# A change to a kernel

A Trainium2 kernel in raw Bass. Each change is traced through the code before it is run; then its result is given, and at the end why.

## The inputs

From the reference program:

~~~python
kernel_name = 'mk_xattn_ffn_d2_seqx_r8_1a2919'
~~~

The reference program's inputs, by name, type and shape:

~~~text
x: float32 [8, 128, 128]
ctx_1024: float32 [8, 120, 128]
mask_BxS2_bk0: bool [8, 120]
L0_xattn_Wv: float32 [8, 8]
L0_xattn_Wk: float32 [8, 8]
L0_xattn_Wq: float32 [8, 8]
L0_xattn_Wo: float32 [128, 128]
L0_xattn_bo: float32 [128]
L0_ffn_shared_up: float32 [2, 64, 128]
L0_ffn_shared_down: float32 [2, 128, 64]
L0_ffn_routed_up: float32 [16, 64, 128]
L0_ffn_routed_down: float32 [16, 128, 64]
L0_ffn_router_w: float32 [16, 128]
L1_xattn_Wq: float32 [128, 128]
L1_xattn_bq: float32 [128]
L1_xattn_Wk: float32 [128, 128]
L1_xattn_bk: float32 [128]
L1_xattn_Wv: float32 [128, 128]
L1_xattn_bv: float32 [128]
L1_xattn_Wo: float32 [128, 128]
L1_xattn_bo: float32 [128]
L1_ffn_q_node_w: float32 [15, 128]
L1_ffn_q_node_b: float32 [15]
L1_ffn_q_w1: float32 [16, 128, 64]
L1_ffn_q_b1: float32 [16, 64]
L1_ffn_q_w2: float32 [16, 64, 128]
L1_ffn_q_b2: float32 [16, 128]
L1_ffn_k_node_w: float32 [15, 128]
L1_ffn_k_node_b: float32 [15]
L1_ffn_k_w1: float32 [16, 128, 64]
L1_ffn_k_b1: float32 [16, 64]
L1_ffn_k_w2: float32 [16, 64, 128]
L1_ffn_k_b2: float32 [16, 128]
L1_ffn_v_node_w: float32 [15, 128]
L1_ffn_v_node_b: float32 [15]
L1_ffn_v_w1: float32 [16, 128, 64]
L1_ffn_v_b1: float32 [16, 64]
L1_ffn_v_w2: float32 [16, 64, 128]
L1_ffn_v_b2: float32 [16, 128]
~~~

## The kernel

This version passes the check below. Parts that the changes do not touch are left out, as marked.

~~~python
from contextlib import ExitStack
import concourse.bass as bass
from concourse import mybir
F32 = mybir.dt.float32
F32R = mybir.dt.float32r
F16 = mybir.dt.float16
BF16 = mybir.dt.bfloat16
U8 = mybir.dt.uint8
ALU = mybir.AluOpType
ACT = mybir.ActivationFunctionType
AX = mybir.AxisListType
B, T, D = 8, 128, 128
S2 = 120
HEADS, HD = 16, 8
BLOCKS, TILES = 4, 4
HALF = B // 2
NT = HALF * T
NK = HALF * S2
UNITS = B * TILES
VCOLS = 3 * HD + 1
EXPERTS, TOPK, PAIRS = 16, 4, 9
NETS, LEAVES, NODES, CHUNKS = 3, 16, 15, 8
UPB = NETS * CHUNKS
SEL = 64
EPS = 1e-5
SCALE = float(D) ** -0.5
NEG = -1e9
RING, LAG = 4, 2
CUTS, CUT = 6, 512
CUTS0, CUT0 = 3, 384
BIG = 2.0 ** 100
NORMS = ((0, 0), (0, 1), (1, 0), (1, 1), (2, 0), (3, 0), (2, 1), (3, 1))
C_ID, C_SX, C_BX, C_SK, C_BK, C_PART, C_LEAF, C_END = 0, 128, 129, 130, 131, 132, 135, 151
V_BK, V_BV, V_BQ, V_END = 0, 1, 2, 3
R_BO0, R_BO1, R_NB, R_END = 0, 128, 256, 256 + NETS * NODES
def build(nc: bass.Bass, x, ctx, ctxT, mask, consts, gsel, blockw, woT, up0, down0, router,
          attnw, cols, rows, w1, w2, nodew, leafb, out):
    stack = ExitStack()
    with stack:
        def sb(name, shape, dt=F32):
            return stack.enter_context(nc.sbuf_tensor(name, shape, dt))
        def sem(name):
            return stack.enter_context(nc.semaphore(name))
        bank = [stack.enter_context(nc.psum_tensor(f"bank{i}", [128, 512], F32)) for i in range(8)]
        TA, OUT = bank[0], bank[1]
        SC, SCT = (bank[2], bank[4]), (bank[3], bank[5])
        SIDE0, OTURN = bank[6], bank[7]
        UP, GATE, ACC = (bank[4], bank[5]), (bank[6], bank[3]), bank[7]
        FUP, FACC = bank[4:7], (bank[7], bank[3])
        TURN, SIDE, MIX = bank[0], bank[1], bank[2]
# ... lines 51 to 59 left out
        staged = sb("staged", [128, UPB * 128])
# ... lines 61 to 70 left out
        w2h, w2l = sb("w2h", [128, UPB * 128], F32R), sb("w2l", [128, UPB * 128], F32R)
# ... lines 72 to 87 left out
        acth, actl = ring[:, 0:RING, :], ring[:, RING:2 * RING, :]
# ... lines 89 to 107 left out
        rest = sb("rest", [T, HALF, EXPERTS])
        gate = sb("gate", [T, HALF, EXPERTS])
        gres = sb("gres", [T, HALF, EXPERTS])
        gparts = sb("gparts", [T, HALF, 3, EXPERTS], BF16)
        gT = sb("gT", [48, 2, NT], BF16)
        shared = sb("shared", [128, 8 * NT])
        gelu = shared[:, 0:2 * NT].rearrange("p (i t) -> p i t", i=2)
        gated = shared[:, 2 * NT:4 * NT].rearrange("p (i t) -> p i t", i=2)
        gsel_f32 = shared[0:48, 0:2 * NT].rearrange("p (c m) -> p c m", c=PAIRS - 1)
        maskf, kT1, vT1, cB = (shared[:, i * B * S2:(i + 1) * B * S2] for i in range(4))
        qkvT = shared[:, 0:NETS * NT].rearrange("p (n t) -> p n t", n=NETS)
        vnat = shared[:, NETS * NT:(NETS + 1) * NT].rearrange("p (b d) -> p b d", b=HALF)
        yT = sb("yT", [D, NT])
        mscale = sb("mscale", [128, B * S2])
# ... lines 122 to 145 left out
        s_w0, s_w1, s_w2 = sem("w0_loaded"), sem("w1_loaded"), sem("w2_loaded")
# ... lines 147 to 157 left out
        s_hi0, s_lo0, s_hi1, s_lo1, s_hi2, s_lo2 = (
            sem("w0_hi"), sem("w0_lo"), sem("w1_hi"), sem("w1_lo"), sem("w2_hi"), sem("w2_lo"))
# ... lines 160 to 163 left out
        s_up, s_gb, s_ge, s_ga, s_ah, s_al, s_dn = (
            sem("moe_up"), sem("gate_spread"), sem("gelu"), sem("gated"), sem("act_hi"), sem("act_lo"), sem("moe_down"))
# ... lines 166 to 177 left out
        def out_bank(b):
            return TA if b == B - 1 else OTURN
        block = stack.enter_context(nc.Block())
        @block.sync
        def _(sp):
# ... lines 183 to 186 left out
            sp.dma_start(ctx_sb[:, :, :], ctx.rearrange("b s d -> s b d")).then_inc(s_ctx, 16)
            sp.dma_start(staged[:, UP0], up0).then_inc(s_w0, 16)
            sp.dma_start(staged[:, DOWN0], down0).then_inc(s_w0, 16)
            sp.wait_ge(s_lo0, 2 * CUTS0)
            sp.dma_start(staged[:, :], w1).then_inc(s_w1, 16)
            sp.wait_ge(s_lo1, CUTS)
            sp.dma_start(staged[:, :], w2).then_inc(s_w2, 16)
            for b in range(B):
                sp.wait_ge(s_out, b + 1)
# ... lines 196 to 198 left out
        def _(pool):
            def reciprocal_deviation(k):
                pool.wait_ge(s_mv, k + 1)
                pool.tensor_scalar(vareps[:, k, :], meanvar[:, k, :, 1], EPS, None, ALU.add).then_inc(s_ve, 1)
                pool.wait_ge(s_ve, k + 1)
                pool.tensor_tensor(rstd[:, k, :], vareps[:, k, :], minushalf[:, :], ALU.pow).then_inc(s_rstd, 1)
            def prob_lo(n):
                pool.wait_ge(s_ph, n + 1)
                if n >= 3:
                    pool.wait_ge(s_pv, n - 2)
                pool.tensor_tensor(probl[:, n % 3, :], probT[:, n % 3, :], probh[:, n % 3, :], ALU.subtract).then_inc(s_pl, 1)
            def xlo(k):
                pool.wait_ge(s_xh, k + 1)
                pool.tensor_tensor(xl[:, k % 2, :], xnT[:, :], xh[:, k % 2, :].bitcast(F32), ALU.subtract).then_inc(s_xl, 1)
            def moe_lo(m):
                pool.wait_ge(s_ah, m + 1)
                if m >= RING:
                    pool.wait_ge(s_dn, m - RING + 1)
                src = gated if m % PAIRS else gelu
                pool.tensor_tensor(actl[:, m % RING, :], src[:, m % 2, :], acth[:, m % RING, :].bitcast(F32), ALU.subtract
                                   ).then_inc(s_al, 1)
            pool.memset(minushalf[:, :], -0.5).then_inc(s_memset, 1)
            pool.memset(vparts[:, :, :, 3 * HD:VCOLS], 1.0).then_inc(s_memset, 1)
            pool.memset(selrow[:, :, 3, :, :], 0.0).then_inc(s_selzero, 1)
            pool.wait_ge(s_memset, 1)
            reciprocal_deviation(0)
            pool.wait_ge(s_early, 16 * 4)
            pool.tensor_copy(idb[:, :], ident).then_inc(s_idb, 1)
            reciprocal_deviation(1)
            for n in range(UNITS):
                prob_lo(n)
                if n == 0:
                    pool.wait_ge(s_x, 16)
                    pool.wait_ge(s_mid, 16 * 6)
                    pool.tensor_tensor(xres[:, :, :], x0[:, :, :], rows_sb[:, None, R_BO0:R_BO0 + D].broadcast_to([T, B, D]),
                                       ALU.add).then_inc(s_xbo, 1)
                    pool.tensor_copy(gsel_sb[:, :, :], gsel_f32).then_inc(s_gsel, 1)
                if 4 <= n < 4 + 2 * CUTS0:
                    k = n - 4
                    lo, hi = (up0l, down0l)[k // CUTS0], (up0h, down0h)[k // CUTS0]
                    c = slice(k % CUTS0 * CUT0, (k % CUTS0 + 1) * CUT0)
                    pool.wait_ge(s_hi0, k + 1)
                    pool.tensor_tensor(lo[:, c], staged[:, k * CUT0:(k + 1) * CUT0], hi[:, c].bitcast(F32), ALU.subtract
                                       ).then_inc(s_lo0, 1)
                if 15 <= n < 15 + CUTS:
                    k = n - 15
                    pool.wait_ge(s_hi1, k + 1)
                    c = slice(k * CUT, (k + 1) * CUT)
                    pool.tensor_tensor(w1l[:, c], staged[:, c], w1h[:, c].bitcast(F32), ALU.subtract).then_inc(s_lo1, 1)
                if n == 22:
                    reciprocal_deviation(2)
                if n == 27:
                    xlo(0)
            for m in range(PAIRS):
                moe_lo(m)
                if m == 2:
                    reciprocal_deviation(3)
                if m == 4:
                    xlo(1)
            for m in range(PAIRS, 2 * PAIRS):
                moe_lo(m)
                if m == PAIRS + 1:
                    reciprocal_deviation(4)
            reciprocal_deviation(5)
            xlo(2)
            reciprocal_deviation(6)
            reciprocal_deviation(7)
            xlo(3)
        @block.scalar
        def _(act):
# ... lines 269 to 277 left out
            def sign_x(b):
                act.wait_ge(s_xraw, b + 1)
                if b:
                    act.wait_ge(s_xst, b)
                act.activation(usplit[:, 0, :], TA[:, :], ACT.Identity, scale=c_sb[:, C_SX:C_SX + 1]).then_inc(s_xsign, 1)
            def sign_k(b):
                act.wait_ge(s_kraw, b + 1)
                if b:
                    act.wait_ge(s_kst, b)
                act.activation(usplit[:, 1, 0:BLOCKS * S2], TA[:, 0:BLOCKS * S2], ACT.Identity, scale=c_sb[:, C_SK:C_SK + 1]
                               ).then_inc(s_ksign, 1)
            def value_part(k):
                act.wait_ge(s_ctx, 16)
                if k:
                    act.wait_ge(s_vp, 2)
                src = ctx_sb if k == 0 else shared[0:S2, 4 * NT:6 * NT].rearrange("s (b d) -> s b d", b=B)
                act.activation(vparts[:, :, :, k * HD:(k + 1) * HD].rearrange("s b h e -> s (b h) e"),
                               src[:, :, :].rearrange("s b (h e) -> s (b h) e", e=HD), ACT.Copy).then_inc(s_vp, 1)
            def exp_unit(n):
                act.wait_ge(s_sT, n + 1)
                if n >= 3:
                    act.wait_ge(s_pl, n - 2)
                act.activation(probT[:, n % 3, :], SCT[n % 2][0:S2, :], ACT.Exp, scale=SCALE).then_inc(s_p, 1)
            def prob_hi(n):
                act.wait_ge(s_p, n + 1)
                if n >= 3:
                    act.wait_ge(s_pv, n - 2)
                act.activation(probh[:, n % 3, :], probT[:, n % 3, :], ACT.Copy).then_inc(s_ph, 1)
            def turn_out(b):
                act.wait_ge(s_onp, b + 1)
                if b:
                    act.wait_ge(s_y0, b)
                act.activation(onT[:, :], out_bank(b)[:, 0:T], ACT.Copy).then_inc(s_onT, 1)
            def context_product(i):
                act.wait_ge(s_ck, i + 1)
                if i == 0:
                    act.wait_ge(s_gsel, 1)
                    act.wait_ge(s_vp, 4)
                dst, bias = [(kT1, V_BK), (vT1, V_BV), (aK, None), (cB, None)][i // 2]
                h = i % 2
                kw = {} if bias is None else {"bias": cols_sb[:, bias:bias + 1]}
                act.activation(dst[:, h * NK:(h + 1) * NK], SIDE0[:, 0:NK], ACT.Identity, **kw).then_inc(s_ckr, 1)
            def split_x(k):
                q = (0, 1, 3, 5)[k]
                act.wait_ge(s_xnT, q + 1)
                if k >= 2:
                    act.wait_ge(s_up, PAIRS * (k - 1))
                act.activation(xh[:, k % 2, :], xnT[:, :], ACT.Copy).then_inc(s_xh, 1)
            def exp_logits(h):
                act.wait_ge(s_lsh, h + 1)
                act.activation(lexp[:, :, :], lshift[:, :, :], ACT.Exp).then_inc(s_lex, 1)
            def w0_hi(k):
                if k == 0:
                    act.wait_ge(s_w0, 32)
                hi, c = (up0h, down0h)[k // CUTS0], slice(k % CUTS0 * CUT0, (k % CUTS0 + 1) * CUT0)
                act.activation(hi[:, c], staged[:, k * CUT0:(k + 1) * CUT0], ACT.Copy).then_inc(s_hi0, 1)
            def w1_hi(k):
                if k == 0:
                    act.wait_ge(s_w1, 16)
                c = slice(k * CUT, (k + 1) * CUT)
                act.activation(w1h[:, c], staged[:, c], ACT.Copy).then_inc(s_hi1, 1)
            sign_x(0)
            sign_k(0)
            value_part(0)
            value_part(1)
            for n in range(UNITS):
                b, p = divmod(n, TILES)
                if p == 0 and b >= 2:
# ... lines 346 to 350 left out
                if p == 1 and b + 1 < B:
                    sign_k(b + 1)
                if 2 <= n < 2 + 2 * CUTS0:
                    w0_hi(n - 2)
                if 14 <= n < 14 + CUTS:
                    w1_hi(n - 14)
                if 4 <= n < 12:
                    context_product(n - 4)
                if n == 26:
                    split_x(0)
                if n == 28:
                    exp_logits(0)
            turn_out(B - 2)
            def moe_hi(m):
                if m % PAIRS:
                    act.wait_ge(s_ga, m - m // PAIRS)
                else:
                    act.wait_ge(s_ge, m + 1)
                if m >= RING:
                    act.wait_ge(s_dn, m - RING + 1)
                src = gated if m % PAIRS else gelu
                act.activation(acth[:, m % RING, :], src[:, m % 2, :], ACT.Copy).then_inc(s_ah, 1)
            def moe_gelu(m):
                act.wait_ge(s_up, m + 1)
                if m == 0:
                    act.wait_ge(s_lb, 10)
                if m >= 2:
                    act.wait_ge(s_al, m - 1)
                act.activation(gelu[:, m % 2, :], UP[m % 2][:, :], ACT.Gelu).then_inc(s_ge, 1)
            def take_y(h):
                act.wait_ge(s_dn, PAIRS * (h + 1))
                if h:
                    act.wait_ge(s_yb, h)
                act.activation(yT[:, :], ACC[:, :], ACT.Copy).then_inc(s_yT, 1)
            def w2_hi(k):
                if k == 0:
                    act.wait_ge(s_w2, 16)
                c = slice(k * CUT, (k + 1) * CUT)
                act.activation(w2h[:, c], staged[:, c], ACT.Copy).then_inc(s_hi2, 1)
            def attn1_exp(h):
                act.wait_ge(s_am, 4 * h + 3)
                if h:
                    act.wait_ge(s_apT, h)
                for i in range(HALF):
                    act.activation(aexp[:, i, 0:S2], sc2[:, i * S2:(i + 1) * S2], ACT.Exp, bias=amax[:, i:i + 1],
                                   accum_out=asum[:, i:i + 1]).then_inc(s_ae, 1)
            def attn1_pT(h):
                act.wait_ge(s_apT, h + 1)
                if h:
                    act.wait_ge(s_av, h)
                act.activation(apT[0:S2, :, :].rearrange("p b t -> p (b t)"), TURN[0:S2, :], ACT.Copy).then_inc(s_aT, 1)
            def ffn_hi(m):
                act.wait_ge(s_fu, m + 1)
                if m >= RING:
                    act.wait_ge(s_fd, m - RING + 1)
                act.activation(acth[:, m % RING, :], FUP[m % 3][:, :], ACT.Relu).then_inc(s_fh, 1)
            def take_net(j):
                act.wait_ge(s_net, j + 1)
                if j == 3:
                    act.wait_ge(s_ds, 1)
                if j == 5:
                    act.wait_ge(s_vb, 1)
                act.activation(qkvT[:, j % 3, :], FACC[j % 2][:, :], ACT.Copy).then_inc(s_qkv, 1)
            def self_exp(h):
                act.wait_ge(s_dm, 2 * h + 2)
                for i in range(HALF):
                    act.activation(aexp[:, i, :], SIDE[:, i * T:(i + 1) * T], ACT.Exp, scale=SCALE, bias=amax[:, i:i + 1],
                                   accum_out=asum[:, i:i + 1]).then_inc(s_de, 1)
            def self_pT(h):
                act.wait_ge(s_dpT, h + 1)
                if h:
                    act.wait_ge(s_do, h)
                act.activation(apT[:, :, :].rearrange("p b t -> p (b t)"), TURN[:, :], ACT.Copy).then_inc(s_dT, 1)
            for c in range(PAIRS):
                moe_gelu(c)
                if c:
                    moe_hi(c - 1)
                if c == 1:
                    turn_out(B - 1)
                if c == 5:
                    split_x(1)
                if c == 7:
                    exp_logits(1)
            moe_hi(PAIRS - 1)
            for c in range(PAIRS):
                m = PAIRS + c
                moe_gelu(m)
                if c:
                    moe_hi(m - 1)
                if c == 1:
                    take_y(0)
                if c == 6:
                    attn1_exp(0)
            moe_hi(2 * PAIRS - 1)
            for k in range(CUTS):
                w2_hi(k)
            take_y(1)
            attn1_pT(0)
            split_x(2)
            for k in range(UPB):
                ffn_hi(k)
                if k >= CHUNKS and k % CHUNKS == 4:
                    take_net(k // CHUNKS - 1)
                if k == 9:
# ... lines 455 to 474 left out
        def _(dve):
            def ln_stats(k):
                l, h = NORMS[k]
                dve.wait_ge(*[(s_x, 16), (s_x1, HALF * (h + 1)), (s_x2, h + 1), (s_x3, HALF * (h + 1))][l])
                for i in range(HALF):
                    dve.bn_stats(stats[:, i, :], xs[l][:, HALF * h + i, :]).then_inc(s_stats, 1)
                dve.wait_ge(s_stats, HALF * (k + 1))
                for i in range(HALF):
                    last = dve.bn_aggr(meanvar[:, k, i, :], stats[:, i, :])
                last.then_inc(s_mv, 1)
            def normalize(k):
                l, h = NORMS[k]
                dve.wait_ge(s_rstd, k + 1)
                if k > 2:
                    dve.wait_ge(s_tp, k - 2)
                for i in range(HALF):
                    dve.tensor_scalar(xn[:, i, :], xs[l][:, HALF * h + i, :], meanvar[:, k, i, 0:1], rstd[:, k, i:i + 1],
                                      ALU.subtract, ALU.mult).then_inc(s_xn, 1)
            def take_xnT(q):
                dve.wait_ge(s_tp, q + 1)
                if q:
                    dve.wait_ge(*[(s_lg, 1), (s_lg, 2), (s_as, 1), (s_ns, 1), (s_as, 2)][q - 1])
                if q in (1, 2, 4):
                    dve.wait_ge(s_xl, {1: 1, 2: 2, 4: 3}[q])
                dve.tensor_copy(xnT[:, :], (SIDE0 if q == 0 else TURN)[:, :]).then_inc(s_xnT, 1)
# ... lines 500 to 507 left out
            def stack_x(b):
                dve.wait_ge(s_xsign, b + 1)
                if b >= 2:
                    dve.wait_ge(s_sT, 4 * b - 4)
                dve.scalar_tensor_tensor(xst[:, b % 2, :, :].rearrange("p j t -> p (j t)"), TA[:, :],
                                         c_sb[:, C_BX:C_BX + 1], usplit[:, 0, :].bitcast(F32), ALU.mult, ALU.add
                                         ).then_inc(s_xst, 1)
# ... lines 515 to 530 left out
            def max_unit(n):
                dve.wait_ge(s_sc, n + 1)
                if n >= 4:
                    dve.wait_ge(s_sT, n - 3)
                dve.tensor_reduce(negmax[:, n % 4, :], SC[n % 2][:, 0:BLOCKS * S2].rearrange("t (j k) -> t j k", k=S2),
                                  AX.X, ALU.max, negate=True).then_inc(s_nm, 1)
            def normalize_out(b):
                O = OUT[:, 0:HEADS * VCOLS].rearrange("t (h v) -> t h v", v=VCOLS)
                dve.wait_ge(s_pv, TILES * (b + 1))
                dve.reciprocal(rden[:, :], O[:, :, 3 * HD]).then_inc(s_rd, 1)
                dve.tensor_reduce(osum[:, :].rearrange("t (h e) -> t h e", e=HD),
                                  O[:, :, 0:3 * HD].rearrange("t h (s e) -> t h e s", s=3), AX.X, ALU.add).then_inc(s_rd, 1)
                dve.wait_ge(s_rd, 2 * b + 2)
                if b:
                    dve.wait_ge(s_onp, b)
                dve.tensor_tensor(onorm[:, :].rearrange("t (h e) -> t h e", e=HD), osum[:, :].rearrange("t (h e) -> t h e", e=HD),
                                  rden[:, :, None].broadcast_to([T, HEADS, HD]), ALU.mult).then_inc(s_on, 1)
            def add_x1(b):
                dve.wait_ge(s_y0, b + 1)
                dve.wait_ge(s_xbo, 1)
                dve.tensor_tensor(xres[:, b, :], out_bank(b)[:, D:2 * D], xres[:, b, :], ALU.add).then_inc(s_x1, 1)
            def mask_scale():
                dve.wait_ge(s_mid, 16 * 6)
                dve.wait_ge(s_gsel, 1)
                dve.tensor_scalar(mscale[:, :], mask_u8[:, :], SCALE, None, ALU.mult).then_inc(s_mk, 1)
            def mask_negative():
                dve.tensor_scalar(mneg, mask_u8[:, :], -NEG, NEG, ALU.mult, ALU.add).then_inc(s_mk, 1)
            def mask_bias_scale():
                dve.wait_ge(s_ckr, 8)
                dve.wait_ge(s_mk, 2)
                dve.tensor_tensor(cmask[:, :], cB, mscale[:, :], ALU.mult).then_inc(s_mk, 1)
            def mask_bias_add():
                dve.wait_ge(s_mk, 3)
                dve.tensor_tensor(cmask[:, :], cmask[:, :], mneg, ALU.add).then_inc(s_mk, 1)
            def take_vo(h):
                dve.wait_ge(s_ck, 9 + h)
                dve.tensor_tensor(vo[:, HALF * h:HALF * (h + 1), :], SIDE0[0:S2, :].rearrange("s (b d) -> s b d", d=D),
                                  rows_sb[0:S2, None, R_BO1:R_BO1 + D].broadcast_to([S2, HALF, D]), ALU.add).then_inc(s_vo, 1)
            def gate_start(h):
                L = (SIDE0 if h == 0 else MIX)[:, 0:HALF * EXPERTS].rearrange("t (b e) -> t b e", e=EXPERTS)
                dve.wait_ge(s_lg, h + 1)
                dve.tensor_reduce(lmax[:, :], L, AX.X, ALU.max).then_inc(s_gstep, 1)
                dve.wait_ge(s_gstep, 17 * h + 1)
                if h:
                    dve.wait_ge(s_lex, h)
                dve.tensor_tensor(lshift[:, :, :], L, lmax[:, :, None].broadcast_to([T, HALF, EXPERTS]), ALU.subtract
                                  ).then_inc(s_lsh, 1)
            def gate_step(h, step):
                g0 = 17 * h
                if step == 0:
                    softmax_sum(h, g0)
                if step == 1:
                    four_largest(g0)
                if step == 2:
                    gate_off_top(g0)
                if step == 3:
                    gate_in_parts(h, g0)
# ... lines 588 to 595 left out
            def four_largest(g0):
                dve.wait_ge(s_gstep, g0 + 4)
                for i in range(HALF):
                    dve.max(top8[:, i, :], probs[:, i, :]).then_inc(s_gstep, 1)
                dve.wait_ge(s_gstep, g0 + 8)
                dve.memset(top8[:, :, TOPK:8], -1.0).then_inc(s_gstep, 1)
            def gate_off_top(g0):
                dve.wait_ge(s_gstep, g0 + 9)
                for i in range(HALF):
                    dve.match_replace(rest[:, i, :], top8[:, i, :], probs[:, i, :], 0.0).then_inc(s_gstep, 1)
                dve.wait_ge(s_gstep, g0 + 13)
                dve.tensor_tensor(gate[:, :, :], probs[:, :, :], rest[:, :, :], ALU.subtract).then_inc(s_gstep, 1)
            def gate_in_parts(h, g0):
                dve.wait_ge(s_gstep, g0 + 14)
# ... lines 610 to 612 left out
                dve.wait_ge(s_gstep, g0 + 15)
                dve.tensor_tensor(gres[:, :, :], gate[:, :, :], gparts[:, :, 0, :], ALU.subtract).then_inc(s_gstep, 1)
                dve.wait_ge(s_gstep, g0 + 16)
                dve.tensor_copy(gparts[:, :, 1, :], gres[:, :, :]).then_inc(s_gstep, 1)
                dve.wait_ge(s_gstep, g0 + 17)
                dve.tensor_tensor(gparts[:, :, 2, :], gres[:, :, :], gparts[:, :, 1, :], ALU.subtract).then_inc(s_gp, 1)
            def take_gateT(h):
                dve.wait_ge(s_gTp, h + 1)
                dve.tensor_copy(gT[:, h, :], (SIDE0 if h == 0 else MIX)[0:48, :].bitcast(BF16)[:, 0:NT]).then_inc(s_gT, 1)
            def moe_gated(m):
                r = m - m // PAIRS - 1
                dve.wait_ge(s_ge, m + 1)
                dve.wait_ge(s_gb, r + 1)
                if m >= 2:
                    dve.wait_ge(s_al, m - 1)
                dve.tensor_tensor(gated[:, m % 2, :], gelu[:, m % 2, :], GATE[r % 2][:, :], ALU.mult).then_inc(s_ga, 1)
            def add_x2(h):
                dve.wait_ge(s_yb, h + 1)
                half = xres[:, HALF * h:HALF * (h + 1), :].rearrange("t b d -> t (b d)")
                dve.tensor_tensor(half, TURN[:, :], half, ALU.add).then_inc(s_x2, 1)
            def attn1_mask(h):
                dve.wait_ge(s_as, h + 1)
                dve.wait_ge(s_mk, 4)
                dve.tensor_tensor(sc1, SIDE[:, 0:NK], mscale[:, h * NK:(h + 1) * NK], ALU.mult).then_inc(s_am, 1)
                dve.wait_ge(s_am, 4 * h + 1)
                if h:
                    dve.wait_ge(s_ae, HALF * h)
                dve.tensor_tensor(sc2[:, :], sc1, cmask[:, h * NK:(h + 1) * NK], ALU.add).then_inc(s_am, 1)
                dve.wait_ge(s_am, 4 * h + 2)
                dve.tensor_reduce(amax[:, :], sc2[:, :].rearrange("t (b k) -> t b k", k=S2), AX.X, ALU.max, negate=True
                                  ).then_inc(s_am, 1)
            def add_x3(h):
                dve.wait_ge(s_ae, HALF * (h + 1))
                dve.reciprocal(arec[:, :], asum[:, :]).then_inc(s_am, 1)
                dve.wait_ge(s_am, 4 * h + 4)
                dve.wait_ge(s_av, h + 1)
                for i in range(HALF):
                    b = HALF * h + i
                    dve.scalar_tensor_tensor(xres[:, b, :], MIX[:, i * T:(i + 1) * T], arec[:, i:i + 1], xres[:, b, :],
                                             ALU.mult, ALU.add).then_inc(s_x3, 1)
            def leaf_part(k):
                if k == 0:
# ... lines 655 to 657 left out
                src = sres[:, :, :] if k else leafb_sb[:, :, :]
                dve.tensor_copy(spart[:, k, :, :], src).then_inc(s_lb, 1)
                dve.wait_ge(s_lb, 2 * k + 1)
                dve.tensor_tensor(spart[:, 2, :, :] if k else sres[:, :, :], src, spart[:, k, :, :], ALU.subtract).then_inc(s_lb, 1)
            def leaf_merge(k):
                part = spart[:, k, :, :].rearrange("p a n -> p (a n)")
# ... lines 664 to 666 left out
                if k == 0:
                    dve.tensor_scalar(merged, part, take, None, ALU.mult).then_inc(s_lb, 1)
                else:
                    dve.scalar_tensor_tensor(merged, part, take, merged, ALU.mult, ALU.add).then_inc(s_lb, 1)
            def leaf_down():
                dve.wait_ge(s_lb, 7)
                dve.tensor_copy(ldown[:, :, :], scomb[:, :, 64:192]).then_inc(s_lb, 1)
            def leaf_up(a):
                dve.tensor_tensor(lup[:, a, :, :], scomb[:, a, None, 0:64].broadcast_to([128, LEAVES, 64]),
                                  c_sb[:, C_LEAF:C_LEAF + LEAVES, None].broadcast_to([128, LEAVES, 64]), ALU.mult
                                  ).then_inc(s_lb, 1)
            def w2_lo(k):
                dve.wait_ge(s_hi2, k + 1)
                c = slice(k * CUT, (k + 1) * CUT)
                dve.tensor_tensor(w2l[:, c], staged[:, c], w2h[:, c].bitcast(F32), ALU.subtract).then_inc(s_lo2, 1)
            def route(h):
                t0 = 11 * h
                dve.wait_ge(s_ns, h + 1)
                dve.tensor_tensor(nscore[:, :, :], SIDE[:, 0:HALF * NETS * NODES].rearrange("t (b n) -> t b n", b=HALF),
                                  rows_sb[:, None, R_NB:R_NB + NETS * NODES].broadcast_to([T, HALF, NETS * NODES]), ALU.add
                                  ).then_inc(s_tree, 1)
                dve.wait_ge(s_tree, t0 + 1)
                dve.tensor_scalar(right[:, :, :].rearrange("t g n -> t (g n)"), nscore[:, :, :].rearrange("t b n -> t (b n)"),
                                  0.0, None, ALU.is_ge).then_inc(s_tree, 1)
                dve.wait_ge(s_tree, t0 + 2)
                dve.tensor_copy(lev[1][:, :, 1], right[:, :, 0]).then_inc(s_tree, 1)
                dve.tensor_scalar(lev[1][:, :, 0], right[:, :, 0], -1.0, 1.0, ALU.mult, ALU.add).then_inc(s_tree, 1)
                for d in range(1, 4):
                    n = 2 ** d
                    dve.wait_ge(s_tree, t0 + 2 + 2 * d)
                    kids = lev[d + 1][:, :, :].rearrange("t g (n two) -> t g n two", two=2)
                    dve.tensor_tensor(kids[:, :, :, 1], lev[d][:, :, :], right[:, :, n - 1:2 * n - 1], ALU.mult).then_inc(s_tree, 1)
                    dve.wait_ge(s_tree, t0 + 3 + 2 * d)
                    dve.tensor_tensor(kids[:, :, :, 0], lev[d][:, :, :], kids[:, :, :, 1], ALU.subtract).then_inc(s_tree, 1)
                dve.wait_ge(s_tree, t0 + 10)
                leaf = lev[4][:, :, :].rearrange("t (b n) l -> t b n l", b=HALF)
                if h:
                    dve.wait_ge(s_selp, h)
                dve.tensor_scalar(selrow[:, :, 0:3, 0, :], leaf, -1.0, 1.0, ALU.mult, ALU.add).then_inc(s_tree, 1)
                for s in (1, 2, 3):
                    last = dve.tensor_copy(selrow[:, :, 0:3, s, :], leaf)
                last.then_inc(s_selrow, 1)
            def take_selT(h):
                dve.wait_ge(s_selp, h + 1)
                dve.tensor_copy(selT[:, h, :, :], SIDE[:, :].bitcast(BF16).rearrange("p (a t) -> p a t", a=2)).then_inc(s_selT, 1)
            def ffn_lo(m):
                dve.wait_ge(s_fh, m + 1)
                if m >= RING:
                    dve.wait_ge(s_fd, m - RING + 1)
                dve.scalar_tensor_tensor(actl[:, m % RING, :], FUP[m % 3][:, :], 0.0, acth[:, m % RING, :].bitcast(F32),
                                         ALU.max, ALU.subtract).then_inc(s_fl, 1)
            def self_v(h):
                dve.wait_ge(s_vb, h + 1)
                if h:
                    dve.wait_ge(s_do, h)
                dve.tensor_copy(vnat[:, :, :].rearrange("t b d -> t (b d)"), TURN[:, :]).then_inc(s_vn, 1)
            def self_max(h):
                dve.wait_ge(s_ds, h + 1)
                dve.tensor_reduce(dmax[:, :], SIDE[:, :].rearrange("t (b k) -> t b k", k=T), AX.X, ALU.max).then_inc(s_dm, 1)
                dve.wait_ge(s_dm, 2 * h + 1)
                dve.tensor_scalar(amax[:, :], dmax[:, :], -SCALE, None, ALU.mult).then_inc(s_dm, 1)
            def self_rec(h):
                dve.wait_ge(s_de, HALF * (h + 1))
                dve.reciprocal(arec[:, :], asum[:, :]).then_inc(s_dr, 1)
# ... lines 731 to 790 left out
                    gate_start(0)
                if n >= 29:
                    gate_step(0, n - 29)
            add_x1(B - 2)
            gate_step(0, 3)
            take_gateT(0)
            for c in range(PAIRS):
                if c:
                    moe_gated(c)
                if c == 0:
                    normalize_out(B - 1)
                if c == 2:
                    add_x1(B - 1)
                    ln_stats(3)
                if c == 3:
                    normalize(3)
                if c == 4:
                    take_xnT(1)
                if c == 6:
                    gate_start(1)
                if c == 8:
                    for step in range(4):
                        gate_step(1, step)
            take_gateT(1)
            for c in range(PAIRS):
                if c:
                    moe_gated(PAIRS + c)
                if c == 2:
                    add_x2(0)
                    ln_stats(4)
                if c == 4:
                    normalize(4)
                    take_xnT(2)
                if c == 5:
                    attn1_mask(0)
            for k in range(CUTS):
                w2_lo(k)
            add_x3(0)
            ln_stats(5)
            normalize(5)
            take_xnT(3)
            route(0)
            take_selT(0)
# ... lines 834 to 872 left out
        def _(pe):
            def split_product(dst, w, x_, w_cols, first, last):
                (wh, wl), (x_hi, x_lo) = w, x_
                pe.matmul(dst, wl[:, w_cols], x_hi, start=first, stop=False)
                pe.matmul(dst, wh[:, w_cols], x_lo, start=False, stop=False)
                return pe.matmul(dst, wh[:, w_cols], x_hi, start=False, stop=last)
# ... lines 879 to 893 left out
            def keys(p, j, b):
                return kst[32 * p:32 * p + 32, b % 2, j, :]
            def queries(p, j, b):
                return xst[32 * p:32 * p + 32, b % 2, j, :]
# ... lines 898 to 919 left out
            def values(n):
                b, p = divmod(n, TILES)
                pe.wait_ge(s_ph, n + 1)
                pe.wait_ge(s_pl, n + 1)
                if n == 0:
                    pe.wait_ge(s_vp, 4)
                    pe.wait_ge(s_memset, 2)
                    pe.wait_ge(s_cvo, 1)
                if p == 0 and b:
                    pe.wait_ge(s_rd, 2 * b)
                for j in range(BLOCKS):
                    h = BLOCKS * j + p
                    dst = OUT[:, h * VCOLS:(h + 1) * VCOLS]
                    pe.matmul(dst, probl[:, n % 3, j * T:(j + 1) * T], vparts[:, b, h, :], start=True, stop=False)
                    last = pe.matmul(dst, probh[:, n % 3, j * T:(j + 1) * T], vparts[:, b, h, :], start=False, stop=True)
                last.then_inc(s_pv, 1)
            def turn_out(b):
                pe.wait_ge(s_on, b + 1)
                if b == B - 1:
                    pe.wait_ge(s_kst, B)
                elif b:
                    pe.wait_ge(s_x1, b)
                pe.transpose(out_bank(b)[:, 0:T], onorm[:, :], ident).then_inc(s_onp, 1)
            def project_out(b):
                pe.wait_ge(s_onT, b + 1)
                pe.matmul(out_bank(b)[:, D:2 * D], onT[:, :], cvo[:, :], start=True, stop=True).then_inc(s_y0, 1)
            def context_product(i):
                h = i % 2
                if i:
                    pe.wait_ge(s_ckr, i)
                lhsT, rhs = [(attnw_sb[:, 1, :], ctxT_sb), (attnw_sb[:, 2, :], ctxT_sb), (attnw_sb[:, 0, :], kT1),
                             (cols_sb[:, V_BQ:V_BQ + 1].broadcast_to([128, 128]), kT1)][i // 2]
                pe.matmul(SIDE0[:, 0:NK], lhsT, rhs[:, h * NK:(h + 1) * NK], start=True, stop=True).then_inc(s_ck, 1)
# ... lines 953 to 961 left out
            def turn_xn(q):
                pe.wait_ge(s_xn, HALF * (q + 1))
                pe.wait_ge(*[(s_vo, 2), (s_x1, B), (s_xnT, 2), (s_aT, 1), (s_xnT, 4), (s_aT, 2)][q])
                for i in range(HALF):
                    last = pe.transpose((SIDE0 if q == 0 else TURN)[:, i * T:(i + 1) * T], xn[:, i, :], ident)
                last.then_inc(s_tp, 1)
            def logits(h):
                pe.wait_ge(s_xnT, h + 1)
                for i in range(HALF):
                    last = pe.matmul((SIDE0 if h == 0 else MIX)[:, i * EXPERTS:(i + 1) * EXPERTS], xnT[:, i * T:(i + 1) * T],
                                     router_sb[:, :], start=True, stop=True)
                last.then_inc(s_lg, 1)
            def gateT(h):
                pe.wait_ge(s_gp, h + 1)
                for i in range(HALF):
                    last = pe.transpose((SIDE0 if h == 0 else MIX)[0:48, :].bitcast(BF16)[:, i * T:(i + 1) * T],
                                        gparts[:, i, :, :].rearrange("t s e -> t (s e)"), idb[:, :])
                last.then_inc(s_gTp, 1)
            def moe_up(m):
                h, c = divmod(m, PAIRS)
                if c == 0:
                    pe.wait_ge(s_xl, h + 1)
                if m >= 2:
                    pe.wait_ge(s_ge, m - 1)
                split_product(UP[m % 2][:, :], (up0h, up0l), (xh[:, h, :], xl[:, h, :]), slice(c * 128, (c + 1) * 128), True, True
                              ).then_inc(s_up, 1)
            def moe_gate(m):
                r = m - m // PAIRS - 1
                if m % PAIRS == 1:
                    pe.wait_ge(s_gT, m // PAIRS + 1)
                if r >= 2:
                    pe.wait_ge(s_ga, r - 1)
                pe.matmul(GATE[r % 2][:, :], gsel_sb[:, m % PAIRS - 1, :], gT[:, m // PAIRS, :], start=True, stop=True
                          ).then_inc(s_gb, 1)
            def moe_down(m):
                h, c = divmod(m, PAIRS)
                pe.wait_ge(s_al, m + 1)
                if c == 0:
                    pe.wait_ge(*((s_yT, h) if h else (s_x1, B - 1)))
                split_product(ACC[:, :], (down0h, down0l), (acth[:, m % RING, :], actl[:, m % RING, :]),
                              slice(c * 128, (c + 1) * 128), c == 0, c == PAIRS - 1).then_inc(s_dn, 1)
            def turn_y(h):
                pe.wait_ge(s_yT, h + 1)
                pe.wait_ge(s_xnT, 2 * h + 2)
                for i in range(HALF):
                    last = pe.transpose(TURN[:, i * T:(i + 1) * T], yT[:, i * T:(i + 1) * T], ident)
                last.then_inc(s_yb, 1)
            def attn1_scores(h):
                pe.wait_ge(s_xnT, 3 + 2 * h)
                if h:
                    pe.wait_ge(s_selT, 1)
                for i in range(HALF):
                    b = HALF * h + i
                    last = pe.matmul(SIDE[:, i * S2:(i + 1) * S2], xnT[:, i * T:(i + 1) * T], aK[:, b * S2:(b + 1) * S2],
                                     start=True, stop=True)
                last.then_inc(s_as, 1)
            def attn1_pT(h):
                pe.wait_ge(s_ae, HALF * (h + 1))
                for i in range(HALF):
                    last = pe.transpose(TURN[0:S2, i * T:(i + 1) * T], aexp[:, i, 0:S2], ident)
                last.then_inc(s_apT, 1)
            def attn1_values(h):
                pe.wait_ge(s_aT, h + 1)
                pe.wait_ge(*((s_x3, HALF * h) if h else (s_gT, 2)))
                for i in range(HALF):
                    b = HALF * h + i
                    last = pe.matmul(MIX[:, i * T:(i + 1) * T], apT[0:S2, i, :], vo[:, b, :], start=True, stop=True)
                last.then_inc(s_av, 1)
            def node_scores(h):
                pe.wait_ge(s_xnT, 4 + 2 * h)
                pe.wait_ge(s_late, 32)
                pe.wait_ge(s_am, 4 * h + 1)
                for i in range(HALF):
                    last = pe.matmul(SIDE[:, i * NETS * NODES:(i + 1) * NETS * NODES], xnT[:, i * T:(i + 1) * T],
                                     nodew_sb[:, :], start=True, stop=True)
                last.then_inc(s_ns, 1)
# ... lines 1038 to 1045 left out
            def net_rows(net):
                return slice(SEL * (net % 2), SEL * (net % 2) + SEL), net // 2
# ... lines 1048 to 1081 left out
            def self_turn_v(h):
                pe.wait_ge(s_qkv, NETS * (h + 1))
                pe.wait_ge(*((s_dT, 2) if h else (s_xnT, 6)))
                for i in range(HALF):
                    last = pe.transpose(TURN[:, i * T:(i + 1) * T], qkvT[:, 2, i * T:(i + 1) * T], ident)
                last.then_inc(s_vb, 1)
# ... lines 1088 to 1094 left out
            def self_pT(h):
                pe.wait_ge(s_de, HALF * (h + 1))
                pe.wait_ge(s_vn, 1)
                for i in range(HALF):
                    last = pe.transpose(TURN[:, i * T:(i + 1) * T], aexp[:, i, :], ident)
                last.then_inc(s_dpT, 1)
            def self_values(h):
                pe.wait_ge(s_dT, h + 1)
                pe.wait_ge(s_vn, h + 1)
                pe.wait_ge(*((s_out, HALF) if h else (s_x3, B)))
                for i in range(HALF):
                    last = pe.matmul(MIX[:, i * T:(i + 1) * T], apT[:, i, :], vnat[:, i, :], start=True, stop=True)
                last.then_inc(s_do, 1)
# ... lines 1108 to 1137 left out
                if n == 26:
                    logits(0)
            project_out(B - 2)
            pe.wait_ge(s_lo0, 2 * CUTS0)
            pe.wait_ge(s_nm, UNITS)
            pe.wait_ge(s_p, UNITS)
            for c in range(PAIRS + LAG):
                if c < PAIRS:
                    moe_up(c)
                    if c == 1:
                        gateT(0)
                    if c:
                        moe_gate(c)
                if c < 2:
                    values(UNITS - 2 + c)
                if c == 2:
                    turn_out(B - 1)
                if c == 3:
                    project_out(B - 1)
                if c == 5:
                    turn_xn(1)
                if c == 6:
                    logits(1)
                if c == 10:
                    gateT(1)
                if c >= LAG:
                    moe_down(c - LAG)
            for c in range(PAIRS + LAG):
                m = PAIRS + c
                if c < PAIRS:
                    moe_up(m)
                    if c == 1:
                        turn_y(0)
                    if c:
                        moe_gate(m)
                if c >= LAG:
                    moe_down(m - LAG)
                if c == 4:
                    turn_xn(2)
                if c == 5:
                    attn1_scores(0)
                if c == 8:
                    attn1_pT(0)
                if c == 10:
                    attn1_values(0)
            turn_xn(3)
            node_scores(0)
            turn_sel(0)
            for k in range(UPB + LAG):
                if k == 2:
# ... lines 1188 to 1279 left out
def kernel(**inputs):
# ... lines 1281 to 1286 left out
    for name, a in _layout(inputs).items():
        arrays[f"in_{name}_dram"] = a
        args.append(nc.dram_tensor(f"in_{name}_dram", a.shape, _mybir.dt.from_np(a.dtype), kind="ExternalInput").ap())
    args.append(nc.dram_tensor("out_0_dram", (B, T, D), _mybir.dt.from_np(_np.dtype("float32")), kind="ExternalOutput").ap())
# ... lines 1291 to 1294 left out
~~~

## The check

Each version is built for the chip and then run in the instruction-level simulator with its race detector on. The run must end, and the outputs must be finite and agree with the reference within bounds. A version can fail by a data race, a semaphore race, a deadlock, NaN or inf, wrong values, a read of memory that it has not written, or a refusal by the build. The simulator fills memory that was never written with NaN and refuses most reads of bytes that still belong to an earlier tile.

## Change 1, to the kernel above

~~~diff
--- before.py
+++ after.py
@@ -25,7 +25,8 @@
 EPS = 1e-5
 SCALE = float(D) ** -0.5
 NEG = -1e9
-RING, LAG = 4, 2
+RING = 4
+LAG0, LAG = 3, 2
 CUTS, CUT = 6, 512
 CUTS0, CUT0 = 3, 384
 BIG = 2.0 ** 100
@@ -111,8 +112,8 @@
         gparts = sb("gparts", [T, HALF, 3, EXPERTS], BF16)
         gT = sb("gT", [48, 2, NT], BF16)
         shared = sb("shared", [128, 8 * NT])
-        gelu = shared[:, 0:2 * NT].rearrange("p (i t) -> p i t", i=2)
-        gated = shared[:, 2 * NT:4 * NT].rearrange("p (i t) -> p i t", i=2)
+        gated = shared[:, 0:RING * NT].rearrange("p (i t) -> p i t", i=RING)
+        gelu = shared[:, 6 * NT:8 * NT].rearrange("p (i t) -> p i t", i=2)
         gsel_f32 = shared[0:48, 0:2 * NT].rearrange("p (c m) -> p c m", c=PAIRS - 1)
         maskf, kT1, vT1, cB = (shared[:, i * B * S2:(i + 1) * B * S2] for i in range(4))
         qkvT = shared[:, 0:NETS * NT].rearrange("p (n t) -> p n t", n=NETS)
@@ -214,9 +215,13 @@
                 pool.wait_ge(s_ah, m + 1)
                 if m >= RING:
                     pool.wait_ge(s_dn, m - RING + 1)
-                src = gated if m % PAIRS else gelu
-                pool.tensor_tensor(actl[:, m % RING, :], src[:, m % 2, :], acth[:, m % RING, :].bitcast(F32), ALU.subtract
+                src = gated[:, m % RING, :] if m % PAIRS else gelu[:, m % 2, :]
+                pool.tensor_tensor(actl[:, m % RING, :], src, acth[:, m % RING, :].bitcast(F32), ALU.subtract
                                    ).then_inc(s_al, 1)
+            def w2_lo(k):
+                pool.wait_ge(s_hi2, k + 1)
+                c = slice(k * CUT, (k + 1) * CUT)
+                pool.tensor_tensor(w2l[:, c], staged[:, c], w2h[:, c].bitcast(F32), ALU.subtract).then_inc(s_lo2, 1)
             pool.memset(minushalf[:, :], -0.5).then_inc(s_memset, 1)
             pool.memset(vparts[:, :, :, 3 * HD:VCOLS], 1.0).then_inc(s_memset, 1)
             pool.memset(selrow[:, :, 3, :, :], 0.0).then_inc(s_selzero, 1)
@@ -245,10 +250,13 @@
                     pool.wait_ge(s_hi1, k + 1)
                     c = slice(k * CUT, (k + 1) * CUT)
                     pool.tensor_tensor(w1l[:, c], staged[:, c], w1h[:, c].bitcast(F32), ALU.subtract).then_inc(s_lo1, 1)
+                if 27 <= n < 27 + CUTS:
+                    w2_lo(n - 27)
                 if n == 22:
                     reciprocal_deviation(2)
                 if n == 27:
                     xlo(0)
+            w2_lo(CUTS - 1)
             for m in range(PAIRS):
                 moe_lo(m)
                 if m == 2:
@@ -336,6 +344,11 @@
                     act.wait_ge(s_w1, 16)
                 c = slice(k * CUT, (k + 1) * CUT)
                 act.activation(w1h[:, c], staged[:, c], ACT.Copy).then_inc(s_hi1, 1)
+            def w2_hi(k):
+                if k == 0:
+                    act.wait_ge(s_w2, 16)
+                c = slice(k * CUT, (k + 1) * CUT)
+                act.activation(w2h[:, c], staged[:, c], ACT.Copy).then_inc(s_hi2, 1)
             sign_x(0)
             sign_k(0)
             value_part(0)
@@ -354,6 +367,8 @@
                     w0_hi(n - 2)
                 if 14 <= n < 14 + CUTS:
                     w1_hi(n - 14)
+                if 26 <= n < 26 + CUTS:
+                    w2_hi(n - 26)
                 if 4 <= n < 12:
                     context_product(n - 4)
                 if n == 26:
@@ -368,13 +383,15 @@
                     act.wait_ge(s_ge, m + 1)
                 if m >= RING:
                     act.wait_ge(s_dn, m - RING + 1)
-                src = gated if m % PAIRS else gelu
-                act.activation(acth[:, m % RING, :], src[:, m % 2, :], ACT.Copy).then_inc(s_ah, 1)
+                src = gated[:, m % RING, :] if m % PAIRS else gelu[:, m % 2, :]
+                act.activation(acth[:, m % RING, :], src, ACT.Copy).then_inc(s_ah, 1)
             def moe_gelu(m):
                 act.wait_ge(s_up, m + 1)
                 if m == 0:
                     act.wait_ge(s_lb, 10)
-                if m >= 2:
+                if m >= 2 and (m - 2) % PAIRS:
+                    act.wait_ge(s_ga, m - 2 - (m - 2) // PAIRS)
+                elif m >= 2:
                     act.wait_ge(s_al, m - 1)
                 act.activation(gelu[:, m % 2, :], UP[m % 2][:, :], ACT.Gelu).then_inc(s_ge, 1)
             def take_y(h):
@@ -382,11 +399,6 @@
                 if h:
                     act.wait_ge(s_yb, h)
                 act.activation(yT[:, :], ACC[:, :], ACT.Copy).then_inc(s_yT, 1)
-            def w2_hi(k):
-                if k == 0:
-                    act.wait_ge(s_w2, 16)
-                c = slice(k * CUT, (k + 1) * CUT)
-                act.activation(w2h[:, c], staged[:, c], ACT.Copy).then_inc(s_hi2, 1)
             def attn1_exp(h):
                 act.wait_ge(s_am, 4 * h + 3)
                 if h:
@@ -442,8 +454,6 @@
                 if c == 6:
                     attn1_exp(0)
             moe_hi(2 * PAIRS - 1)
-            for k in range(CUTS):
-                w2_hi(k)
             take_y(1)
             attn1_pT(0)
             split_x(2)
@@ -623,9 +633,9 @@
                 r = m - m // PAIRS - 1
                 dve.wait_ge(s_ge, m + 1)
                 dve.wait_ge(s_gb, r + 1)
-                if m >= 2:
-                    dve.wait_ge(s_al, m - 1)
-                dve.tensor_tensor(gated[:, m % 2, :], gelu[:, m % 2, :], GATE[r % 2][:, :], ALU.mult).then_inc(s_ga, 1)
+                if m >= RING:
+                    dve.wait_ge(s_al, m - RING + 1)
+                dve.tensor_tensor(gated[:, m % RING, :], gelu[:, m % 2, :], GATE[r % 2][:, :], ALU.mult).then_inc(s_ga, 1)
             def add_x2(h):
                 dve.wait_ge(s_yb, h + 1)
                 half = xres[:, HALF * h:HALF * (h + 1), :].rearrange("t b d -> t (b d)")
@@ -675,10 +685,6 @@
                 dve.tensor_tensor(lup[:, a, :, :], scomb[:, a, None, 0:64].broadcast_to([128, LEAVES, 64]),
                                   c_sb[:, C_LEAF:C_LEAF + LEAVES, None].broadcast_to([128, LEAVES, 64]), ALU.mult
                                   ).then_inc(s_lb, 1)
-            def w2_lo(k):
-                dve.wait_ge(s_hi2, k + 1)
-                c = slice(k * CUT, (k + 1) * CUT)
-                dve.tensor_tensor(w2l[:, c], staged[:, c], w2h[:, c].bitcast(F32), ALU.subtract).then_inc(s_lo2, 1)
             def route(h):
                 t0 = 11 * h
                 dve.wait_ge(s_ns, h + 1)
@@ -823,8 +829,6 @@
                     take_xnT(2)
                 if c == 5:
                     attn1_mask(0)
-            for k in range(CUTS):
-                w2_lo(k)
             add_x3(0)
             ln_stats(5)
             normalize(5)
@@ -1141,7 +1145,7 @@
             pe.wait_ge(s_lo0, 2 * CUTS0)
             pe.wait_ge(s_nm, UNITS)
             pe.wait_ge(s_p, UNITS)
-            for c in range(PAIRS + LAG):
+            for c in range(PAIRS + LAG0):
                 if c < PAIRS:
                     moe_up(c)
                     if c == 1:
@@ -1160,9 +1164,9 @@
                     logits(1)
                 if c == 10:
                     gateT(1)
-                if c >= LAG:
-                    moe_down(c - LAG)
-            for c in range(PAIRS + LAG):
+                if c >= LAG0:
+                    moe_down(c - LAG0)
+            for c in range(PAIRS + LAG0):
                 m = PAIRS + c
                 if c < PAIRS:
                     moe_up(m)
@@ -1170,8 +1174,8 @@
                         turn_y(0)
                     if c:
                         moe_gate(m)
-                if c >= LAG:
-                    moe_down(m - LAG)
+                if c >= LAG0:
+                    moe_down(m - LAG0)
                 if c == 4:
                     turn_xn(2)
                 if c == 5:
~~~

### Trace

1. The diff, hunk by hunk.
   - `RING = 4` is kept, and `LAG0, LAG = 3, 2` appears.
   - `gated` becomes four slots in `shared` columns 0:2048. `gelu` moves to columns 3072:4096.
   - Pool `moe_lo` reads `gated[:, m % RING, :]`. Pool gains `w2_lo` at n = 27..31, plus one call after the loop (`staged`, `w2h`, `w2l`, `s_hi2`, `s_lo2`).
   - ACT gains `w2_hi` at n = 26..31 and loses the six late calls. `moe_hi` reads the new slots. `moe_gelu` waits on `s_ga` or `s_al`.
   - DVE `moe_gated` writes slot `m % RING` and waits on `s_al` from m = 4. DVE loses `w2_lo`.
   - PE runs both mixture loops for `PAIRS + LAG0` = 12 trips, with `moe_down(c - LAG0)` and `moe_down(m - LAG0)`.

2. Columns of `shared`. With NT = 512 there are 4096 columns, so both views fit. The older views are `maskf` 0:960, `kT1` 960:1920, `vT1` 1920:2880, `cB` 2880:3840. Can gated(1), in columns 512:1024, overwrite `gsel_f32` or `kT1` early? DVE's `mask_scale` waits on `s_gsel` 1, `mask_bias_scale` on `s_ckr` 8 and `take_vo` on `s_ck` 9 and 10. These follow the last reads of `gsel_f32`, `kT1` and `vT1` respectively.
   New `gelu` overlaps `cB`, which `mask_bias_scale` reads. ACT's first gelu waits on `s_lb` 10, a DVE count. The DVE call order is in the lines left out, as are any further aliases of `shared` such as `mneg`, so that overlap is not fully decided here.

3. Slot reuse. moe_gated(4) writes slot 0 and waits on `s_al` 1. moe_gated(10) writes slot 2, last used by m = 6, and waits on `s_al` 7, so lo(6) is done. Each `s_al` comes after Pool waited on `s_ah`, which puts ACT's read earlier too. For gelu, m = 5 waits on `s_ga` 3, which is gated(3), the DVE reader of slot 1. m = 10 waits on 8, gated(8). m = 11 follows m - 2 = 9, where gelu itself is split, and waits on `s_al` 10, lo(9). All counts name the right reader.

4. The w2 split. ACT at n = 26 waits on `s_w2` 16. SP issues that load after `s_lo1` 6, which Pool gives at n = 20 after ACT's n = 19. Pool at n = 27 waits on `s_hi2` 1 from ACT's n = 26, and the final call waits on 6 from n = 31. ACT's `exp_unit(n)` needs `s_pl` n - 2, which is Pool trip n - 3, so no circle appears. `s_lo2` now has Pool as its only writer. The subtraction's operands are all in SBUF, which GpSimd can reach. Whether `w2h` or `w2l` serves as scratch earlier, and where `ffn_down` waits, is not printed.

5. First mixture loop with LAG0 = 3. Does a down product delayed to c + 3 starve the ring? hi(m) needs `s_dn` m - 3, that is down(m - 4), issued in PE trip m - 1. hi(4) in ACT trip 5 needs down(0) of PE trip 3. In trip 3 PE first does project_out(7), which waits on `s_onT` 8; ACT's `turn_out(B - 1)` comes at its c = 1 after hi(0), and needs PE's `turn_out` of trip 2. That resolves.
   Trip 5: turn_xn(1) needs normalize(3), which needs Pool's reciprocal_deviation(3) after lo(2); hi(2) needs only gated(2). Trip 6: logits(1) needs take_xnT(1), which follows gated(4). Trip 10: gateT(1) needs `s_gp` 2, from DVE's c = 8. Trip 11: down(8), so `s_dn` = 9. The loop ends.

6. Second loop, early trips. c = 1: turn_y(0) needs `s_yT` 1. ACT's take_y(0) waits on `s_dn` 9, already reached. c = 3: down(9) waits on `s_yT` 1 and `s_al` 10, both coming. c = 4: down(10), then turn_xn(2), which needs normalize(4) after Pool's reciprocal_deviation(4), itself after lo(10). c = 5: attn1_scores(0) feeds attn1_mask(0). c = 8: attn1_pT(0) on PE needs `s_ae` 4 from ACT's attn1_exp(0) at its c = 6. That ACT trip needs `s_dn` 11 for hi(14), which is down(10) from PE's c = 4. None of these stalls.

7. Second loop, last trips. The lag shifts the down products but the fixed trip numbers stay.
   - c = 10: `moe_down(m - LAG0)` has m = 19, so it issues down(16), and `s_dn` reaches 17. Then `if c == 10: attn1_values(0)` runs.
   - c = 11: m = 20 issues down(17), which would bring `s_dn` to 18.
   What does attn1_values(0) need? It begins `pe.wait_ge(s_aT, h + 1)`, so `s_aT` >= 1. Its producer is ACT's `attn1_pT(0)`, ending `.then_inc(s_aT, 1)`.

8. ACT's order after its second loop reads `moe_hi(2 * PAIRS - 1)`, `take_y(1)`, `attn1_pT(0)`. take_y(1) begins `act.wait_ge(s_dn, PAIRS * (h + 1))`, that is 18. hi(17) needs only `s_dn` 14 and passes, so ACT stops in take_y(1) at `s_dn` = 17. Could another line raise either count? The printed increment of `s_dn` is the `.then_inc(s_dn, 1)` of `moe_down`, once per call, and PE has issued m = 0..16. `s_aT` is raised only in ACT's `attn1_pT`. An engine's own stream does not pass a wait it has not met; the Trainium skill gives each engine its own instruction stream, synchronised only through semaphores.
   The circle is: PE at trip 10 waits on `s_aT` 1; ACT waits on `s_dn` 18; the missing increment belongs to PE's trip 11, behind PE's wait. With the former LAG of 2, trip 10 issued down(17) before attn1_values(0), so the count of 18 was due first.

9. The remaining DVE removal: with `w2_lo` gone, DVE reaches add_x3(0) and waits on `s_av` 1, the increment of the very attn1_values(0) that cannot start. DVE stalls too, and no output half is finished.

10. Weighing. The slot counts of step 3, the early split of step 4 and the first loop close. The `cB` overlap of step 2 rests partly on unseen lines and is only possible. The circle of steps 7 and 8 is formed by printed lines and holds on every schedule. The forecast is a deadlock at PE's attn1_values(0), with ACT held in take_y(1).

Verdict before the run: it deadlocks (chance of passing: 2 in 100).

### Result

The version deadlocked.

~~~text
DeadlockException: Deadlock detected!
simulate(): machine quiescent with 25 timeline(s) still parked — deadlock:
  core 0 I-1420: parked on SemWait { wait: SyncWait { sync_type: semaphore, id: 179, ant_name: Some("attn1_out"), wait_mode: sem_ge_imm, wait_value: Some(1), wait_reg: None }, receive_overhead_ns: 7 }
  core 0 I-296: parked on SemWait { wait: SyncWait { sync_type: semaphore, id: 120, ant_name: Some("meanvar"), wait_mode: sem_ge_imm, wait_value: Some(6), wait_reg: None }, receive_overhead_ns: 35 }
  core 0 I-2991: parked on SemWait { wait: SyncWait { sync_type: semaphore, id: 178, ant_name: Some("attn1_pT"), wait_mode: sem_ge_imm, wait_value: Some(1), wait_reg: None }, receive_overhead_ns: 12 }
[cut]
~~~

## Trying a fix

Steps 7 to 9 found this. Likely, as semaphore declarations are left out, "attn1_pT" at 1 is PE's `s_aT` wait in attn1_values(0), "attn1_out" at 1 is DVE's `s_av`; "meanvar" at 6 is Pool's `reciprocal_deviation(5)`. The message is cut. The repair issues down(17) first; `LAG0` stays.

~~~diff
--- before.py
+++ after.py
@@ -1183,5 +1183,5 @@
                 if c == 8:
                     attn1_pT(0)
-                if c == 10:
+                if c == PAIRS + LAG0 - 1:
                     attn1_values(0)
             turn_xn(3)
~~~

Trip 11 now issues down(17) before attn1_values(0), so `s_dn` reaches 18, take_y(1) passes and ACT's attn1_pT(0) gives `s_aT` 1. DVE's add_x3(0) and Pool's sixth `s_mv` count follow. `turn_xn(3)` still comes after the product, and the first loop has no such pair. The remaining risk is a fault that the deadlock hid: an unseen alias of `shared` under the moved `gelu`, or unseen uses of the w2 buffers. Chance of passing: 82 in 100.

The patched version passed the check.

The run confirms that no wait stays unmet; it proves no hunk alone, and nothing was run on a chip. The patch cures the fault, restores the former order of down(17) before `attn1_values(0)`, and gives up none of the change. Calling `attn1_pT(0)` before `take_y(1)` on ACT would also break the circle (not run). The sixth `s_mv` count is one that Pool waits for; DVE's `last.then_inc(s_mv, 1)` raises it. The semaphore readings are guesses at left-out declarations.

## Why change 1 failed

A wait can be met only if its increment does not stand, through any chain of engines, behind that wait. The rule comes from the code. With `LAG` 2, trip 10 issued down(17) before `attn1_values(0)`, and that order protected the original kernel. The Trainium skill's page on hangs lists unsatisfiable semaphore waits as a cause, so a chip would hang too (not run).

The trace in hindsight. The forecast of a deadlock was right, and steps 7 and 8 decided it. Step 9's DVE stall agrees with the message.

Step 2 rested on left-out lines for the `cB` overlap and for `vT1`, whose later read is not printed. Step 4 left open any earlier use of `w2h` and `w2l` and where `ffn_down` waits. The deadlock alone settles none of these. The patched version keeps those views and the early `w2_hi` and `w2_lo` calls as the change set them, so its pass suggests that they hold in the simulator.

To carry over. When a software-pipeline lag grows while other calls stay pinned to fixed trip numbers, recount which increment has been issued before each pinned wait in the last trips. Then check whether the engine that feeds that wait first needs the increment that moved behind it.
